# A change to a kernel

A Trainium2 kernel in raw Bass. Each change is traced through the code before it is run; then its result is given, and at the end why.

## The kernel

This version passes the check below. Parts that the changes do not touch are left out, as marked.

~~~python
import numpy as np
import concourse.bass as bass
from concourse import mybir
from concourse.alu_op_type import AluOpType as ALU
from contextlib import ExitStack
P = 128
BLOCKS_PER_GROUP = 4
TABLES = 2
Y_RING = 16
SUM_LAG = 3
NEG_SLOPE = 0.2
LN_EPS = 1e-5
DENOM_EPS = 1e-10
LOWEST = -3.0e38
def build_program(nc, xT, x, src_cols, dst_cols, src_row, dst_row, eT, w_cols,
                  W0, b0, W1, b1, W2, b2, Wg, Wcat, WcatT, a_src, a_dst, out):
    f32, f32r, bf16, i32 = mybir.dt.float32, mybir.dt.float32r, mybir.dt.bfloat16, mybir.dt.int32
    ACT, AX = mybir.ActivationFunctionType, mybir.AxisListType
    D, N = xT.shape
    E = src_row.shape[0]
    H0, H1, OUT = W0.shape[1], W1.shape[1], W2.shape[1]
    HEADS, HD = a_src.shape[0], a_src.shape[1]
    DK = D // P
    NT = -(-N // P)
    NB = -(-E // P)
    NG = -(-NB // BLOCKS_PER_GROUP)
    GE = BLOCKS_PER_GROUP * P
    HE, HW = GE // 2, P // 2
    rest = E % GE
    assert rest == 0 or rest > HE
    NPAIR = -(-NB // 2)
# ... lines 32 to 34 left out
    KS = S1[2] + R1
# ... lines 36 to 38 left out
    Q = P // 4
    H1Q = 2 * P + 2 * Q
    R2 = H1 - H1Q
    HC = C2 * P
    DUPS = ((H1, H1Q, R2), (2 * P + 3 * Q, 2 * P + Q, Q))
    BIAS = 2 * Q + R2
    assert C2 == 3 and 0 < R2 and 2 * R2 <= Q and R2 + 2 <= Q
    AW = OUT + 2
    BW = OUT + HEADS
    TR = (NT + 1) * P
    TC = 5
    NC = -(-NT // TC)
    TQ = NT * HEADS
    ZERO_ROW = NG * P
    ACC0 = ZERO_ROW + P
    HROWS = ACC0 + TR
    assert D % P == 0 and N + P <= TR and TQ <= P and HEADS == 4
    assert 0 < R1 <= 32 and NG <= P and Y_RING % TABLES == 0
    def rows_of_tile(t):
        return min(P, N - t * P)
    def rows_of_block(b):
        return min(P, E - b * P)
    def blocks_of_group(g):
        return range(g * BLOCKS_PER_GROUP, min((g + 1) * BLOCKS_PER_GROUP, NB))
    def blocks_of_pair(q):
        return range(2 * q, min(2 * q + 2, NB))
    def pairs_of_group(g):
        return range(2 * g, min(2 * g + 2, NPAIR))
    def pairs(g):
        return list(pairs_of_group(g)) if 0 <= g < NG else []
    def edges_of_group(g):
        return min(GE, E - g * GE)
    def k1(c):
        return P if c < F1 else R1
    def k2(m):
        return min(K2, H1 - m * K2)
    def same_rows(blocks):
        full = [b for b in blocks if rows_of_block(b) == P]
        return [r for r in (full, [b for b in blocks if rows_of_block(b) < P]) if r]
    ctx = ExitStack()
    with ctx:
        def sb(name, shape, dt=f32, scope=ctx):
            return scope.enter_context(nc.sbuf_tensor(name, shape, dt))
        def sem(name):
            return ctx.enter_context(nc.semaphore(name))
        TA = nc.dram_tensor("TA", [N, H0], f32).ap()
        TB = nc.dram_tensor("TB", [N + P, 2 * H0], f32).ap()
        TB2 = TB.rearrange("n (k d) -> (n k) d", k=2)
        HT = nc.dram_tensor("HT", [N, BW], f32).ap()
        DT = nc.dram_tensor("DT", [N, HEADS], f32).ap()
        RD = nc.dram_tensor("RD", [1, E], bf16).ap()
        RL = nc.dram_tensor("RL", [1, E], bf16).ap()
        accA = [nc.dram_tensor(f"accA{k}", [TR, AW], f32).ap() for k in range(TABLES)]
        HB = nc.dram_tensor("HB", [HROWS, BW], f32).ap()
# ... lines 93 to 108 left out
        ENDS = 5
# ... lines 110 to 114 left out
        mv = sb("mv", [P, NT, 2])
        std = sb("std", [P, NT])
        rstd = sb("rstd", [P, NT])
        shift = sb("shift", [P, NT])
        eps = sb("eps", [P, 1])
        zeros = sb("zeros", [P, BW])
        sa = ExitStack()
        GAR, TWR, RLR = 4, 2, 4
        GA = sb("GA", [P, GAR * BLOCKS_PER_GROUP, H0], f32r, sa)
        src_f = sb("src_f", [P, NB], f32, sa)
        src_t = sb("src_t", [P, NB], f32, sa)
        dup = sb("dup", [P, NB], f32, sa)
        to_a = sb("to_a", [P, NB], i32, sa)
# ... lines 128 to 163 left out
        TW = sb("TW", [P, TWR, 2, H0], f32r, sa)
# ... lines 165 to 181 left out
        EQR = 3 * BLOCKS_PER_GROUP
# ... lines 183 to 185 left out
        sc, s1, s2 = ExitStack(), ExitStack(), ExitStack()
# ... lines 187 to 192 left out
        part_f = sb("part_f", [P, 2, NG], f32, sc)
        win_tile = sb("win_tile", [P, NG], f32, sc)
        keep = sb("keep", [P, NG], f32, sc)
        steps = sb("steps", [P, 2, NG], f32, sc)
        worst = sb("worst", [P, 3], f32, sc)
        outside = sb("outside", [1, 1], i32, sc)
        in_tile = sb("in_tile", [P, NG, NT], bf16, sc)
        reached = sb("reached", [P, NT, NG], bf16, sc)
        n_f = sb("n_f", [P, NT], f32, sc)
        base_f = sb("base_f", [P, 1], f32, sc)
        passed = sb("passed", [P, NT], f32, sc)
        there = sb("there", [P, NT], f32, sc)
        row_f = sb("row_f", [P, NT], f32, sc)
        row_i = sb("row_i", [P, NT], i32, sc)
        node = sb("node", [P, NT, HEADS], f32, sc)
        ADC = 14
# ... lines 209 to 221 left out
        Wc = sb("Wc", [P, DK, OUT + 2 * HEADS], f32, sc)
        TSR = 2
        tab = sb("tab", [P, TSR, TABLES, TC, AW], f32, s1)
        XTR = 4
        x1T = sb("x1T", [P, XTR, DK, P], f32, s1)
        WcT = sb("WcT", [P, DK, OUT], f32, s1)
        ablk = sb("ablk", [P, DK, 2 * HEADS], f32, s1)
        hst = sb("hst", [P, 4, BW], f32, s1)
        s1.close()
        HGR = 12
        Hg = sb("Hg", [P, HGR * BLOCKS_PER_GROUP, BW], f32, sc)
        REMG = 2
        rem = sb("rem", [P, 2, REMG * GE], bf16, s2)
        HOTR = 4
        hot = sb("hot", [P, HOTR, GE], bf16, s2)
        XBR = 3
# ... lines 238 to 241 left out
        HISTR = 8
# ... lines 243 to 280 left out
        bank = [ctx.enter_context(nc.psum_tensor(f"bank{i}", [P, 512], f32)) for i in range(8)]
        PT, PL1, PG, P2, PY = bank[0:2], bank[2:4], bank[4], bank[5], bank[6:8]
        PAD, PTOP, PS = bank[0:2], bank[2:4], bank[4:8]
        iota_p, node_p = bank[2][:, P:2 * P], bank[3][:, P:P + NT * HEADS].rearrange("p (t h) -> p t h", h=HEADS)
        GH = BLOCKS_PER_GROUP * HEADS
        def weight_p(g):
            return bank[2][:, 2 * P + g % XBR * GH:2 * P + (g % XBR + 1) * GH].rearrange("p (k h) -> p k h", h=HEADS)
        s_const = sem("s_const")
        s_dc = sem("s_dc")
# ... lines 290 to 337 left out
        s_Yc = sem("s_Yc")
        s_scA = [sem(f"s_scA{i}") for i in range(TABLES)]
        s_xn = sem("s_xn")
# ... lines 341 to 355 left out
        s_wa = sem("s_wa")
        s_wac = sem("s_wac")
# ... lines 358 to 360 left out
        s_hc = sem("s_hc")
        s_ht = [sem(f"s_ht{i}") for i in range(4)]
# ... lines 363 to 374 left out
        s_win = sem("s_win")
        s_xb = sem("s_xb")
        s_S = sem("s_S")
        s_dk = sem("s_dk")
        s_carry = sem("s_carry")
        s_hd = [sem(f"s_hd{i}") for i in range(HISTR)]
        s_st = sem("s_st")
        s_fin = [sem(f"s_fin{i}") for i in range(NC)]
        s_factor = sem("s_factor")
        s_den = sem("s_den")
        s_b2 = sem("s_b2")
        s_vw = sem("s_vw")
        s_vl = sem("s_vl")
# ... lines 388 to 394 left out
        VPE, VACT = 4, 4
        VPE1, VACT1 = VPE * NB + 2 * NT, VACT * NB + 4 * NT
        VW = C1 + 2 * C2 + 5
        whole = E // GE
        GROUP_ROWS = [r for r in ((0, whole // 16 * 16, GE), (whole // 16 * 16, whole, GE), (whole, NG, E % GE))
                      if r[0] < r[1] and r[2]]
        RDS = 2 * len(GROUP_ROWS)
        PARTS = 4
        tiles_per_part = -(-NT // PARTS)
        part_of_tile = [t // tiles_per_part for t in range(NT)]
        def part_cols(i):
            return slice(i * tiles_per_part * P, min((i + 1) * tiles_per_part * P, N))
        assert NG % REMG == 0 and NG % ADC == 0 and HGR > 3
        def ring_total(ring, slot, n):
            return 16 * len([i for i in range(n) if i % ring == slot])
        def pieces(t):
            n = rows_of_tile(t)
            return [r for r in ((0, n // 16 * 16), (n // 16 * 16, n)) if r[0] < r[1]]
        def stores(ring, slot):
            return 16 * sum(len(pieces(t)) for t in range(slot, NT, ring))
        def group_arrivals(ring, g):
            return 16 * sum(len(blocks_of_group(i)) for i in range(g % ring, g + 1, ring))
        def wait_stage_n0(eng):
            for k in range(N0R):
                eng.wait_ge(s_ta[k], stores(N0R, k))
                eng.wait_ge(s_tb[k], stores(N0R, k))
            eng.wait_ge(s_rd, 16 * RDS)
            eng.wait_ge(s_pad, 16)
            eng.wait_ge(s_wl, 4)
        def wait_stage_a(eng):
            for k in range(TABLES):
                eng.wait_ge(s_scA[k], ring_total(TABLES, k, NB))
        def tiles_of_chunk(c):
            return range(c * TC, min((c + 1) * TC, NT))
        def load_tables(eng, chunks):
            for c in chunks:
                tiles = tiles_of_chunk(c)
                if c >= TSR:
                    eng.wait_ge(s_res, tiles_of_chunk(c - TSR)[-1] + 1)
                for k, table in enumerate(accA):
                    eng.dma_start(tab[:, c % TSR, k, 0:len(tiles), :],
                                  table[tiles[0] * P:(tiles[-1] + 1) * P, :].rearrange("(t p) d -> p t d", p=P))\
                       .then_inc(s_tab[c % TSR], 16)
        def chunk_arrivals(c):
            return 16 * TABLES * len(range(c % TSR, c + 1, TSR))
        def wait_windows_stored(eng):
            for k in range(HISTR):
                eng.wait_ge(s_hd[k], ring_total(HISTR, k, NG))
        def if_outside(eng):
            eng.wait_ge(s_dc, DC["outside"])
            return eng.If(eng.value_load(outside[0:1, 0:1], min_val=0, max_val=1))
        block = ctx.enter_context(nc.Block())
        DC, B2 = {}, {}
        @block.vector
        def _(dve):
            dc = [0]
            def const(ins, name=None):
                dc[0] += 1
                ins.then_inc(s_dc, 1)
                dve.wait_ge(s_dc, dc[0])
                DC[name] = dc[0]
            def lo(o, full, hi):
                return dve.tensor_tensor(o, full, hi.bitcast(f32), ALU.subtract)
            const(dve.memset(zeros[:, :], 0.0), "zeros")
# ... lines 459 to 474 left out
            def x_lo(i):
                dve.wait_ge(s_xh, i + 1)
                lo(xTl[:, :, part_cols(i)], xTf[:, :, part_cols(i)], xTh[:, :, part_cols(i)]).then_inc(s_xl, 1)
            def receiver_lo(t):
                n = rows_of_tile(t)
                dve.wait_ge(s_n0b, t + 1)
                lo(stB[0:n, t % N0R, 1, :], bank[t % 8][0:n, 0:H0], stB[0:n, t % N0R, 0, :]).then_inc(s_n0l, 1)
# ... lines 482 to 516 left out
            def sender_bias(t):
                n = rows_of_tile(t)
                dve.wait_ge(s_n0, NT + t + 1)
                if t >= N0R:
                    dve.wait_ge(s_ta[t % N0R], 16 * (t // N0R))
                dve.tensor_tensor(stA[0:n, t % N0R, :], bank[(NT + t) % 8][0:n, 0:H0], b0b[0:n, :], ALU.add)\
                    .then_inc(s_n0a, 1)
# ... lines 524 to 550 left out
            def window_hot(g):
                n = edges_of_group(g)
                dve.wait_ge(s_rel[g % RLR], 16 * (g // RLR + 1))
                if g >= TWR:
                    dve.wait_ge(s_T, C1 * (g - TWR + 1))
                dve.tensor_scalar(hot1[:, g % TWR, 0:n], rel[:, g % RLR, 0:n], half_f[:, :], None,
                                  ALU.is_equal).then_inc(s_hot1, 1)
            def h1_lo(g, c):
                u, n = C1 * g + c, edges_of_group(g)
                dve.wait_ge(s_h1h, u + 1)
                if c < F1:
                    last = lo(h1l[:, g % 2, c, 0:n], h1f[:, c, 0:n], h1h[:, g % 2, c, 0:n])
                else:
                    last = lo(h1s[S1[1]:S1[1] + R1, g % 2, 0:n], h1f[0:R1, c, 0:n], h1s[0:R1, g % 2, 0:n])
                last.then_inc(s_h1l, 1)
            def h2_lo(g, m):
                u, n = C2 * g + m, edges_of_group(g)
                dve.wait_ge(s_h2h, u + 1)
                k = min(P, H1 - m * P)
                lo(h2l[0:k, g % 2, m, 0:n], h2f[0:k, m, 0:n], h2h[0:k, g % 2, m, 0:n]).then_inc(s_h2l, 1)
            def edge_lo(g):
                n = edges_of_group(g)
                dve.wait_ge(s_eh, g + 1)
                lo(el[:, g % 2, 0:n], ef[:, g % 2, 0:n], eh[:, g % 2, 0:n]).then_inc(s_el, 1)
            def multiply(q):
                k, n = len(blocks_of_pair(q)), rows_of_block(2 * q)
                dve.wait_ge(s_L2, q + 1)
                dve.wait_ge(s_gate, q + 1)
                if q >= 2:
                    dve.wait_ge(s_ml, q - 1)
                dve.tensor_tensor(mf[0:n, q % 2, 0:k, :].rearrange("p i d -> p (i d)"), P2[0:n, 0:k * OUT],
                                  gate[0:n, q % 2, 0:k, :].rearrange("p i d -> p (i d)"), ALU.mult).then_inc(s_mul, 1)
            def gated_lo(q):
                k, n = len(blocks_of_pair(q)), rows_of_block(2 * q)
                dve.wait_ge(s_mh, q + 1)
                lo(ml[0:n, q % 2, 0:k, 0:OUT], mf[0:n, q % 2, 0:k, :], mh[0:n, q % 2, 0:k, 0:OUT]).then_inc(s_ml, 1)
# ... lines 587 to 623 left out
            for s in range(-2, NG + 1):
# ... lines 625 to 649 left out
                if 0 <= s + 1 < NG:
                    h1_lo(s + 1, 2)
                    h1_lo(s + 1, 3)
            def row_stats(tiles, base):
                for t in tiles:
                    n = rows_of_tile(t)
                    dve.wait_ge(s_res, base + t + 1)
                    dve.bn_stats(stats[0:n, t, :], xn[0:n, t, :]).then_inc(s_stat, 1)
                for t in tiles:
                    n = rows_of_tile(t)
                    dve.wait_ge(s_stat, base + t + 1)
                    dve.bn_aggr(mv[0:n, t, :], stats[0:n, t, :]).then_inc(s_mv, 1)
            def mean_residual(c):
                tiles = tiles_of_chunk(c)
                k, t0 = len(tiles), tiles[0]
                dve.wait_ge(s_tab[c % TSR], chunk_arrivals(c))
                rows = tab[:, c % TSR, :, 0:k, :]
                dve.tensor_tensor(rows[:, 0], rows[:, 0], rows[:, 1], ALU.add).then_inc(s_sum, 1)
                dve.wait_ge(s_sum, c + 1)
                dve.tensor_scalar(cden[:, t0:t0 + k, 0:1], rows[:, 0, :, OUT:OUT + 1], 1.0, None, ALU.max)\
                    .then_inc(s_cden, 1)
                dve.wait_ge(s_cden, c + 1)
                dve.reciprocal(cinv[:, t0:t0 + k, 0:1], cden[:, t0:t0 + k, 0:1]).then_inc(s_cinv, 1)
                dve.wait_ge(s_cinv, c + 1)
                for j, t in enumerate(tiles):
                    n = rows_of_tile(t)
                    dve.scalar_tensor_tensor(xn[0:n, t, :], rows[0:n, 0, j, 0:OUT], cinv[0:n, t, 0:1],
                                             xn[0:n, t, :], ALU.mult, ALU.add).then_inc(s_res, 1)
                row_stats(tiles, 0)
            def norm_factors(c, u):
                tiles = tiles_of_chunk(c)
                v = slice(tiles[0], tiles[-1] + 1)
                dve.wait_ge(s_std, u + 1)
                dve.reciprocal(rstd[:, v], std[:, v]).then_inc(s_rstd, 1)
                dve.wait_ge(s_rstd, u + 1)
                dve.scalar_tensor_tensor(shift[:, v], mv[:, v, 0], -1.0, rstd[:, v], ALU.mult, ALU.mult)\
                    .then_inc(s_shift, 1)
            wait_stage_a(dve)
            const(dve.memset(ablk[:, :, :], 0.0), "ablk")
            const(dve.memset(node[:, :, :], 0.0), "node clear")
            dve.wait_ge(s_xn, 48)
            for c in range(NC):
                mean_residual(c)
                if c >= 1:
                    norm_factors(c - 1, c - 1)
            norm_factors(NC - 1, NC - 1)
            low = low_all[:, 0, :]
            const(dve.tensor_single_scalar(part_i[:, 0, :], low_i[:, :], P.bit_length() - 1, ALU.logical_shift_right))
            const(dve.tensor_single_scalar(part_i[:, 1, :], low_i[:, :], P - 1, ALU.bitwise_and))
            const(dve.tensor_copy(part_f[:, :, :], part_i[:, :, :]))
            const(dve.scalar_tensor_tensor(win_tile[:, :], part_f[:, 1, :], p_f[:, :], part_f[:, 0, :], ALU.is_gt, ALU.add))
            const(dve.memset(keep[:, 0:1], 0.0))
# ... lines 702 to 708 left out
            const(dve.tensor_reduce(worst[:, 1:2], steps[:, 1, 1:NG], AX.X, ALU.max))
            const(dve.scalar_tensor_tensor(worst[:, 2:3], worst[:, 1:2], float(P), worst[:, 0:1], ALU.mult, ALU.max))
            const(dve.tensor_scalar(outside[:, :], worst[0:1, 2:3], float(P), None, ALU.is_ge), "outside")
            const(dve.memset(neg_m[:, 0:1], -LOWEST), "no maximum")
            if rows_of_block(NB - 1) < P:
                const(dve.memset(score[:, NB - 1, :], LOWEST))
            dve.wait_ge(s_hc, NT)
            const(dve.tensor_copy(iota_p, iota_row[:, :]))
            const(dve.tensor_copy(node_p, node[:, :, :]))
            def window_scores(k):
                v = slice(k * ADC, (k + 1) * ADC)
                const(dve.tensor_tensor(picked[:, :, :, :],
                                        node_p.rearrange("p t h -> p h t").unsqueeze(1).to_broadcast([P, ADC, HEADS, NT]),
                                        in_tile[:, v, :].unsqueeze(2).to_broadcast([P, ADC, HEADS, NT]), ALU.mult))
                const(dve.tensor_reduce(ad_w[:, v, :], picked[:, :, :, :], AX.X, ALU.add))
                const(dve.tensor_copy(ad_p[:, 0, v, :], ad_w[:, v, :]))
                const(dve.tensor_tensor(ad_rest[:, :, :], ad_w[:, v, :], ad_p[:, 0, v, :], ALU.subtract))
                const(dve.tensor_copy(ad_p[:, 1, v, :], ad_rest[:, :, :]))
                dve.tensor_tensor(ad_p[:, 2, v, :], ad_rest[:, :, :], ad_p[:, 1, v, :], ALU.subtract).then_inc(s_adw, 1)
            def one_hot(g):
                n, load = edges_of_group(g), g // REMG
                if g % REMG == 0:
                    dve.wait_ge(s_rem[load % 2], 16 * (load // 2 + 1))
                if g >= HOTR:
                    dve.wait_ge(s_ad, g - HOTR + 1)
                a = (g % REMG) * GE
                dve.tensor_scalar(hot[:, g % HOTR, 0:n], rem[:, load % 2, a:a + n], p_f[:, :], None,
                                  ALU.is_equal).then_inc(s_hot, 1)
            def window_rows(g):
                if g >= XBR:
                    dve.wait_ge(s_S, g - XBR + 1)
                for run in same_rows(blocks_of_group(g)):
                    n, b, k = rows_of_block(run[0]), run[0], len(run)
                    j = b % BLOCKS_PER_GROUP
                    last = dve.tensor_tensor(in_window[0:n, g % XBR, j:j + k, :],
                                             iota_p[0:n].unsqueeze(1).to_broadcast([n, k, P]),
                                             rem_c[0:n, b:b + k].unsqueeze(2).to_broadcast([n, k, P]), ALU.is_equal)
                last.then_inc(s_win, 1)
# ... lines 747 to 777 left out
            def running_maximum(g):
                dve.wait_ge(s_sp, g + 1)
                if g >= 2:
                    dve.wait_ge(s_nm, g - 1)
                dve.tensor_reduce(top_g[:, g % 2:g % 2 + 1], PTOP[g % 2][:, 0:P], AX.X, ALU.max).then_inc(s_mg, 1)
                dve.wait_ge(s_mg, g + 1)
                if g >= 1:
                    dve.wait_ge(s_nm, g)
                dve.scalar_tensor_tensor(neg_m[:, g + 1:g + 2], top_g[:, g % 2:g % 2 + 1], -1.0, neg_m[:, g:g + 1],
                                         ALU.mult, ALU.min).then_inc(s_nm, 1)
            def weigh(o, rows, weights, n, k):
                return dve.tensor_tensor(o.rearrange("p k (h d) -> p k h d", d=HD),
                                         rows.rearrange("p k (h d) -> p k h d", d=HD),
                                         weights.unsqueeze(3).to_broadcast([n, k, HEADS, HD]), ALU.mult)
            def weighted_rows(g):
                dve.wait_ge(s_ex, g + 1)
                for run in same_rows(blocks_of_group(g)):
                    n, b, k = rows_of_block(run[0]), run[0], len(run)
                    j, r = b % BLOCKS_PER_GROUP, b % (HGR * BLOCKS_PER_GROUP)
                    last = weigh(xb[0:n, g % XBR, j:j + k, 0:OUT], Hg[0:n, r:r + k, 0:OUT],
                                 weight_p(g)[0:n, j:j + k], n, k)
                last.then_inc(s_xb, 1)
# ... lines 800 to 847 left out
            def step(ins, name=None):
                b2[0] += 1
                ins.then_inc(s_b2, 1)
                dve.wait_ge(s_b2, b2[0])
                B2[name] = b2[0]
            with if_outside(dve):
                dve.wait_ge(s_S, NG)
                dve.wait_ge(s_ad, NG)
                dve.wait_ge(s_carry, NG)
                dve.wait_ge(s_ht[0], stores(4, 0))
                dve.wait_ge(s_ht[1], stores(4, 1))
                dve.wait_ge(s_ht[2], stores(4, 2))
                dve.wait_ge(s_ht[3], stores(4, 3))
                dve.wait_ge(s_st, 32)
                wait_windows_stored(dve)
                step(dve.tensor_copy(srcf_u[:, :], src_c[:, :]), "enter")
                step(dve.tensor_scalar(srct_u[:, :], srcf_u[:, :], trash[:, :], None, ALU.subtract))
                step(dve.memset(m_u[:, OUT:OUT + 1], 1.0))
                step(dve.memset(m_u[:, OUT + 1:AW], 0.0))
                step(dve.memset(h2_u[k2(C2 - 1) // 32 * 32:K2, C2 - 1, :], 1.0), "ones")
# ... lines 868 to 950 left out
                def attended(j):
                    return bank[3 * (c % 2) + j // 2][:, j % 2 * OUT:(j % 2 + 1) * OUT]
# ... lines 953 to 968 left out
        def _(sp):
# ... lines 970 to 1013 left out
            def clear(rows, width, cleared):
                k = rows.shape[0] // P
                sp.dma_start(rows.rearrange("(t p) d -> p t d", p=P),
                             zeros[:, 0:width].unsqueeze(1).to_broadcast([P, k, width])).then_inc(cleared, 16)
            def load_window(g):
                n = edges_of_group(g)
                if g >= RLR:
                    sp.wait_ge(s_hot1, g - RLR + 1)
                sp.dma_start(rel[:, g % RLR, 0:n], RL[0, g * GE:g * GE + n].partition_broadcast(P))\
                  .then_inc(s_rel[g % RLR], 16)
                for i in range(2):
                    first = sp.value_load(low2_i[0:1, i, g:g + 1], min_val=0, max_val=2 * (N - 1))
                    if g >= TWR and i == 0:
                        sp.wait_ge(s_T, C1 * (g - TWR + 1))
                    sp.dma_start(TW[:, g % TWR, i, :].bitcast(f32), TB2[bass.ds(first, P), :]).then_inc(s_tw[g % TWR], 16)
            sp.wait_ge(s_n0, 2 * NT)
            for k in range(N0R):
# ... lines 1031 to 1036 left out
            for g in range(NG):
# ... lines 1038 to 1053 left out
                if g == 6:
                    sp.dma_start(w_c[:, :], w_cols).then_inc(s_xn, 16)
            sp.wait_ge(s_T, C1 * NG)
            full = (N // P) * P
            sp.dma_start(xn[:, 0:N // P, :], x[0:full, :].rearrange("(t p) d -> p t d", p=P)).then_inc(s_xn, 16)
            sp.dma_start(xn[0:N - full, N // P, :], x[full:N, :]).then_inc(s_xn, 16)
            wait_stage_a(sp)
            load_tables(sp, range(TSR))
            sp.dma_start(Wc[:, :, 0:OUT], Wcat.rearrange("(k p) n -> p k n", p=P)).then_inc(s_ldc, 16)
            sp.dma_start(WcT[:, :, :], WcatT.rearrange("(k p) n -> p k n", p=P)).then_inc(s_ldc, 16)
            sp.wait_ge(s_dc, DC["ablk"])
            for h in range(HEADS):
                k, r = divmod(h * HD, P)
                sp.dma_start(ablk[r:r + HD, k, h:h + 1], a_src[h, :, :]).then_inc(s_ldc, 16)
                sp.dma_start(ablk[r:r + HD, k, HEADS + h:HEADS + h + 1], a_dst[h, :, :]).then_inc(s_ldc, 16)
            load_tables(sp, range(TSR, NC))
            for t in range(NT):
                n = rows_of_tile(t)
                sp.wait_ge(s_hc, t + 1)
                for r, e in pieces(t):
                    sp.dma_start(HT[t * P + r:t * P + e, :], hst[r:e, t % 4, :]).then_inc(s_ht[t % 4], 16)
            sp.wait_ge(s_hc, NT)
            full = N // P
            sp.dma_start(DT[0:full * P, :].rearrange("(t p) h -> p t h", p=P), node[:, 0:full, :]).then_inc(s_st, 16)
            sp.dma_start(DT[full * P:N, :], node[0:N - full * P, full, :]).then_inc(s_st, 16)
            def load_remainders(i):
                a, n = i * REMG * GE, min(REMG * GE, E - i * REMG * GE)
                if i >= 2:
                    sp.wait_ge(s_hot, (i - 1) * REMG)
                sp.dma_start(rem[:, i % 2, 0:n], RD[0, a:a + n].partition_broadcast(P)).then_inc(s_rem[i % 2], 16)
            load_remainders(0)
# ... lines 1085 to 1091 left out
            with if_outside(sp):
# ... lines 1093 to 1104 left out
                full = (N // P) * P
                sp.dma_start(xn[:, 0:N // P, :], x[0:full, :].rearrange("(t p) d -> p t d", p=P)).then_inc(s_vw, 16)
                sp.dma_start(xn[0:N - full, N // P, :], x[full:N, :]).then_inc(s_vw, 16)
                for b in range(NB):
                    n = rows_of_block(b)
# ... lines 1110 to 1115 left out
                for t in range(NT + 1):
                    if t >= 1:
                        n = rows_of_tile(t - 1)
                        sp.wait_ge(s_vact, VACT * NB + 4 * t)
                        sp.dma_start(HT[(t - 1) * P:(t - 1) * P + n, :], hst_u[0:n, :]).then_inc(s_vht, 16)
                    if t < NT:
                        sp.dma_start(tab_u[:, :], accA[0][t * P:(t + 1) * P, :]).then_inc(s_vl, 16)
                full = N // P
                sp.dma_start(DT[0:full * P, :].rearrange("(t p) h -> p t h", p=P), node[:, 0:full, :]).then_inc(s_vht, 16)
                sp.dma_start(DT[full * P:N, :], node[0:N - full * P, full, :]).then_inc(s_vht, 16)
                sp.wait_ge(s_vht, 16 * NT + 32)
                for b in range(NB):
                    n = rows_of_block(b)
                    if b >= 1:
                        sp.wait_ge(s_b2, B2[("duplicates", b - 1)])
                    sp.dma_start(dst_u[:, 0:n], dst_row[b * P:b * P + n].partition_broadcast(P)).then_inc(s_vl, 16)
                sp.wait_ge(s_vs, 32 * NB)
            sp.wait_ge(s_st, 32)
            for t in range(NT):
                n = rows_of_tile(t)
                sp.wait_ge(s_x1, NT + t + 1)
                for r, e in pieces(t):
                    sp.dma_start(out[t * P + r:t * P + e, :], xn[r:e, t, :]).then_inc(s_out, 16)
            sp.wait_ge(s_out, stores(1, 0))
        @block.gpsimd
        def _(pool):
# ... lines 1142 to 1146 left out
            def add_to_table(table, rows, sums):
                return pool.indirect_dma_start(
                    out=table, out_offset=bass.IndirectOffsetOnAxis(ap=rows, axis=0), in_=sums, in_offset=None,
                    compute_op=ALU.add)
            def gather_a(b, g):
                n = rows_of_block(b)
                pool.indirect_dma_start(
                    out=GA[0:n, b % (GAR * BLOCKS_PER_GROUP), :].bitcast(f32), out_offset=None, in_=TA,
                    in_offset=bass.IndirectOffsetOnAxis(ap=src_c[0:n, b:b + 1], axis=0)).then_inc(s_ga[g % GAR], 16)
            def scatter_a(b):
                n = rows_of_block(b)
                pool.wait_ge(s_Yc, b + 1)
                if b >= TABLES:
                    pool.wait_ge(s_scA[b % TABLES], 16 * (b // TABLES))
                add_to_table(accA[b % TABLES], to_a[0:n, b:b + 1], ystage[0:n, b % Y_RING, 0:AW])\
                    .then_inc(s_scA[b % TABLES], 16)
# ... lines 1163 to 1174 left out
                        scatter_a(blocks_of_group(behind)[j])
            def gather_h_rows(b, slot, landed):
                n = rows_of_block(b)
                pool.indirect_dma_start(
                    out=Hg[0:n, slot, :], out_offset=None, in_=HT,
                    in_offset=bass.IndirectOffsetOnAxis(ap=src_c[0:n, b:b + 1], axis=0)).then_inc(landed, 16)
            for k in range(4):
                pool.wait_ge(s_ht[k], stores(4, k))
            for g in range(NG):
                if g >= HGR:
                    pool.wait_ge(s_xb, g - HGR + 1)
                for b in blocks_of_group(g):
                    gather_h_rows(b, b % (HGR * BLOCKS_PER_GROUP), s_hg[g % HGR])
            wait_windows_stored(pool)
            pool.wait_ge(s_zrow, 48)
            pool.wait_ge(s_dc, DC["rows"])
            with if_outside(pool):
                pool.wait_ge(s_b2, B2["enter"])
                for b in range(NB):
# ... lines 1194 to 1196 left out
                    pool.indirect_dma_start(
                        out=GA_u[0:n, :], out_offset=None, in_=TA,
                        in_offset=bass.IndirectOffsetOnAxis(ap=src_c[0:n, b:b + 1], axis=0)).then_inc(s_vg, 16)
                    pool.indirect_dma_start(
                        out=GB_u[0:n, :], out_offset=None, in_=TB,
                        in_offset=bass.IndirectOffsetOnAxis(ap=dst_c[0:n, b:b + 1], axis=0)).then_inc(s_vg, 16)
                    pool.wait_ge(s_vact, VACT * (b + 1))
                    pool.wait_ge(s_b2, B2[("to", b)])
# ... lines 1205 to 1212 left out
                for b in range(NB):
# ... lines 1214 to 1217 left out
                    pool.indirect_dma_start(
                        out=ad_u[0:n, :], out_offset=None, in_=DT,
                        in_offset=bass.IndirectOffsetOnAxis(ap=dst_c[0:n, b:b + 1], axis=0)).then_inc(s_vg, 16)
                pool.wait_ge(s_b2, B2["top"])
                pool.partition_all_reduce(top_all[:, :], top[:, :], P, bass.bass_isa.ReduceOp.max).then_inc(s_top, 1)
                for b in range(NB):
                    n = rows_of_block(b)
# ... lines 1225 to 1230 left out
                        pool.wait_ge(s_vs, 16 * (NB + b))
                    add_to_table(HB, to_u[0:n, :], hist[0:n, 0, :]).then_inc(s_vs, 16)
                pool.wait_ge(s_vs, 32 * NB)
            for t in range(NT):
                pool.indirect_dma_start(
                    out=fin[:, t, :], out_offset=None, in_=HB,
                    in_offset=bass.IndirectOffsetOnAxis(ap=row_i[:, t:t + 1], axis=0)).then_inc(s_fin[t // TC], 16)
        @block.tensor
        def _(pe):
            def split_product(o, lh, ll, rh, rl, first, last):
                pe.matmul(o, lh, rh, start=first, stop=False)
                pe.matmul(o, lh, rl, start=False, stop=False)
                return pe.matmul(o, ll, rh, start=False, stop=last)
# ... lines 1244 to 1264 left out
            for u in range(4, 2 * NT):
                if u == 7:
                    pe.wait_ge(s_dc, DC["low"])
                node_part(u)
            def first_hidden(g, c):
# ... lines 1270 to 1301 left out
            def gate_pair(g, q):
                pe.wait_ge(s_el, g + 1)
                if q >= 1:
                    pe.wait_ge(s_gate, q)
                for i, b in enumerate(blocks_of_pair(q)):
                    n, a = rows_of_block(b), (b - g * BLOCKS_PER_GROUP) * P
                    last = split_product(PG[0:n, i * OUT:(i + 1) * OUT], eh[:, g % 2, a:a + n],
                                         el[:, g % 2, a:a + n], Wgh[:, :], Wgl[:, :], True, True)
                last.then_inc(s_G, 1)
# ... lines 1311 to 1325 left out
            def block_sums(b):
                n, q = rows_of_block(b), b // 2
                pe.wait_ge(s_ml, q + 1)
                pe.wait_ge(s_eq, b + 1)
                if b >= 2:
                    pe.wait_ge(s_Yc, b - 1)
                o = PY[b % 2][0:n, 0:AW]
                pe.matmul(o, eqA[0:n, b % EQR, 0:n], mh[0:n, q % 2, b % 2, :], start=True, stop=False)
                pe.matmul(o, eqA[0:n, b % EQR, 0:n], ml[0:n, q % 2, b % 2, :], start=False, stop=True)\
                    .then_inc(s_Y, 1)
# ... lines 1336 to 1338 left out
            def pair_sums(g, i):
                for q in pairs(g)[i:i + 1]:
                    for b in blocks_of_pair(q):
                        block_sums(b)
            for s in range(-1, NG + 2):
                if s == 0:
                    pe.wait_ge(s_dc, DC["ones"])
                if 0 <= s < NG:
                    hidden2(s, 0)
# ... lines 1348 to 1363 left out
                if 0 <= s < NG:
                    hidden2(s, 2)
            pe.wait_ge(s_Yc, NB)
            pe.wait_ge(s_ldc, 16 * (2 + 2 * HEADS))
            for i in range(DK):
                for k in range(DK):
                    last = pe.matmul(bank[0][:, i * 8:i * 8 + 2 * HEADS], WcT[:, k, i * P:(i + 1) * P],
                                     ablk[:, k, :], start=k == 0, stop=k == DK - 1)
            last.then_inc(s_wa, 1)
            pe.wait_ge(s_wac, 1)
            def x1_transposes(t):
                n = rows_of_tile(t)
                pe.wait_ge(s_x1, t + 1)
                if t >= 4:
                    pe.wait_ge(s_x1c, t - 3)
                for k in range(DK):
                    last = pe.transpose(bank[4 + t % 4][:, k * P:k * P + n], xn[0:n, t, k * P:(k + 1) * P],
                                        ident[0:n, 0:n])
                last.then_inc(s_x1t, 1)
            def node_products(t):
                n = rows_of_tile(t)
                pe.wait_ge(s_x1c, t + 1)
                if t >= 4:
                    pe.wait_ge(s_hc, t - 3)
                for k in range(DK):
                    last = pe.matmul(bank[t % 4][0:n, 0:OUT + 2 * HEADS], x1T[:, t % XTR, k, 0:n], Wc[:, k, :],
                                     start=k == 0, stop=k == DK - 1)
                last.then_inc(s_H, 1)
            for t in range(NT + 2):
# ... lines 1393 to 1396 left out
            def destination_scores(g):
                pe.wait_ge(s_hot, g + 1)
                pe.wait_ge(s_adw, g // ADC + 1)
                if g >= 2:
                    pe.wait_ge(s_sc, 3 * (g - 2) + 1)
                for j, b in enumerate(blocks_of_group(g)):
                    n = rows_of_block(b)
                    for part in range(3):
                        last = pe.matmul(PAD[g % 2][0:n, j * HEADS:(j + 1) * HEADS], hot[:, g % HOTR, j * P:j * P + n],
                                         ad_p[:, part, g, :], start=part == 0, stop=part == 2)
                last.then_inc(s_ad, 1)
            def spread_maxima(g):
                pe.wait_ge(s_topc, 2 * g + 2)
                if g >= 2:
                    pe.wait_ge(s_mg, g - 1)
                pe.matmul(PTOP[g % 2][:, 0:P], ones[:, :], diag[:, g % 2, :], start=True, stop=True).then_inc(s_sp, 1)
            def window_sums(g):
                pe.wait_ge(s_win, g + 1)
                pe.wait_ge(s_xb, g + 1)
                if g >= 4:
                    pe.wait_ge(s_carry, g - 3)
                for j, b in enumerate(blocks_of_group(g)):
                    n = rows_of_block(b)
                    last = pe.matmul(PS[g % 4][:, 0:BW], in_window[0:n, g % XBR, j, :], xb[0:n, g % XBR, j, :],
                                     start=j == 0, stop=b == blocks_of_group(g)[-1])
                last.then_inc(s_S, 1)
            pe.wait_ge(s_hc, NT)
            pe.wait_ge(s_x1c, NT)
            for i in range(-2, NG):
# ... lines 1426 to 1431 left out
            with if_outside(pe):
                pe.wait_ge(s_b2, B2["ones"])
                pe.wait_ge(s_vw, 16 * VW)
                for b in range(NB):
# ... lines 1436 to 1448 left out
                    for m in range(C2):
                        k = k2(m) + (m == C2 - 1)
                        pe.matmul(bank[4][0:n, 0:OUT], h2_u[0:k, m, 0:n], W2u[0:k, m, :], start=m == 0, stop=m == C2 - 1)
                    pe.matmul(bank[5][0:n, 0:OUT], e_u[:, 0:n], Wgu[:, :], start=True, stop=True).then_inc(s_vpe, 1)
                    pe.wait_ge(s_b2, B2[("gated", b)])
                    pe.matmul(bank[6][0:n, 0:AW], eq_u[0:n, 0:n], m_u[0:n, :], start=True, stop=True).then_inc(s_vpe, 1)
                for t in range(NT):
                    n = rows_of_tile(t)
# ... lines 1457 to 1465 left out
                for b in range(NB):
# ... lines 1467 to 1470 left out
                    pe.matmul(bank[0][0:n, 0:BW], in_window[0:n, 0, 0, 0:n], xb[0:n, 0, 0, :],
                              start=True, stop=True).then_inc(s_vpe, 1)
        def rows_copy(act, copy, t):
            n = rows_of_tile(t)
            act.wait_ge(s_H, t + 1)
            if t >= 4:
                act.wait_ge(s_ht[t % 4], 16 * (t // 4))
            copy(node[0:n, t, :], bank[t % 4][0:n, BW:BW + HEADS])
            copy(hst[0:n, t % 4, :], bank[t % 4][0:n, 0:BW]).then_inc(s_hc, 1)
        @block.scalar
        def _(act):
            def copy(o, i):
                return act.activation(o, i, ACT.Copy)
            act.wait_ge(s_w0, 16)
            copy(W0h[:, :, :], W0f[:, :, :]).then_inc(s_wh, 1)
# ... lines 1486 to 1506 left out
            def tanh1(g, c):
                u, n = C1 * g + c, edges_of_group(g)
                act.wait_ge(s_T, u + 1)
                if g >= 1:
                    act.wait_ge(s_h1l, u - C1 + 1)
                act.activation(h1f[0:k1(c), c, 0:n], PT[u % 2][0:k1(c), 0:n], ACT.Tanh).then_inc(s_tanh1, 1)
            def h1_hi(g, c):
                u, n = C1 * g + c, edges_of_group(g)
                act.wait_ge(s_tanh1, u + 1)
                if g >= 2:
                    act.wait_ge(s_L1, C2 * (g - 1))
                if c < F1:
                    last = copy(h1h[:, g % 2, c, 0:n], h1f[:, c, 0:n])
                else:
                    for r in (S1[0], S1[2]):
                        last = copy(h1s[r:r + R1, g % 2, 0:n], h1f[0:R1, c, 0:n])
                last.then_inc(s_h1h, 1)
            def h1_chunks(g, chunks):
                for c in chunks:
                    tanh1(g, c)
                for c in chunks:
                    h1_hi(g, c)
# ... lines 1529 to 1541 left out
            def edge_hi(g):
                n = edges_of_group(g)
                act.wait_ge(s_e[g % 2], 16 * (g // 2 + 1))
                if g >= 2:
                    act.wait_ge(s_G, 2 * (g - 1))
                copy(eh[:, g % 2, 0:n], ef[:, g % 2, 0:n]).then_inc(s_eh, 1)
            def gate_copy(q):
                act.wait_ge(s_G, q + 1)
                if q >= 2:
                    act.wait_ge(s_mul, q - 1)
                k, n = len(blocks_of_pair(q)), rows_of_block(2 * q)
                copy(gate[0:n, q % 2, 0:k, :].rearrange("p i d -> p (i d)"), PG[0:n, 0:k * OUT]).then_inc(s_gate, 1)
            def gated_hi(q):
                act.wait_ge(s_mul, q + 1)
                if q >= 2:
                    act.wait_ge(s_Y, 2 * (q - 1))
                k, n = len(blocks_of_pair(q)), rows_of_block(2 * q)
                copy(mh[0:n, q % 2, 0:k, 0:OUT], mf[0:n, q % 2, 0:k, :]).then_inc(s_mh, 1)
            def sums_copy(b, banks, width, done, landed, tables, copied):
                n = rows_of_block(b)
                act.wait_ge(done, b + 1)
                if b >= Y_RING:
                    act.wait_ge(landed[b % tables], 16 * ((b - Y_RING) // tables + 1))
                copy(ystage[0:n, b % Y_RING, 0:width], banks[b % len(banks)][0:n, 0:width]).then_inc(copied, 1)
            wait_stage_n0(act)
            act.wait_ge(s_dc, DC["ones"])
            def pair_copies(g, i):
                for q in pairs(g)[i:i + 1]:
                    for b in blocks_of_pair(q):
                        sums_copy(b, PY, AW, s_Y, s_scA, TABLES, s_Yc)
# ... lines 1572 to 1585 left out
                for q in pairs(s - 1)[1:2]:
                    gate_copy(q)
                    gated_hi(q)
                pair_copies(s - 1, 0)
                if s + 1 < NG:
                    h1_chunks(s + 1, (2, 3))
            wait_stage_a(act)
            act.wait_ge(s_wa, 1)
            copy(Wc[:, :, OUT:OUT + 2 * HEADS],
                 bank[0][:, 0:DK * 8].rearrange("p (i c) -> p i c", c=8)).then_inc(s_wac, 1)
            act.wait_ge(s_dc, DC["node clear"])
            def deviations(c, u):
                tiles = tiles_of_chunk(c)
                v = slice(tiles[0], tiles[-1] + 1)
                act.wait_ge(s_mv, NT * (u // NC) + tiles[-1] + 1)
                act.activation(std[:, v], mv[:, v, 1], ACT.Sqrt, bias=eps[:, :]).then_inc(s_std, 1)
            def normalise(c, u):
                act.wait_ge(s_shift, u + 1)
                for t in tiles_of_chunk(c):
                    n = rows_of_tile(t)
                    act.activation(xn[0:n, t, :], xn[0:n, t, :], ACT.Identity, bias=shift[0:n, t:t + 1],
                                   scale=rstd[0:n, t:t + 1]).then_inc(s_x1, 1)
            deviations(0, 0)
            for t in range(NT):
                if t % TC == 0:
                    if t // TC + 1 < NC:
                        deviations(t // TC + 1, t // TC + 1)
                    normalise(t // TC, t // TC)
                n = rows_of_tile(t)
                act.wait_ge(s_x1t, t + 1)
                if t >= XTR:
                    act.wait_ge(s_H, t - XTR + 1)
                copy(x1T[:, t % XTR, :, 0:n],
                     bank[4 + t % 4][:, 0:DK * P].rearrange("p (k r) -> p k r", r=P)[:, :, 0:n]).then_inc(s_x1c, 1)
                if t >= 2:
                    rows_copy(act, copy, t - 2)
            rows_copy(act, copy, NT - 2)
            rows_copy(act, copy, NT - 1)
            act.wait_ge(s_dc, DC["no maximum"])
            for g in range(NG):
                act.wait_ge(s_nm, g + 1)
# ... lines 1627 to 1689 left out
_INS = ["xT", "x", "src_cols", "dst_cols", "src_row", "dst_row", "eT", "w_cols", "W0", "b0", "W1", "b1",
        "W2", "b2", "Wg", "Wcat", "WcatT", "a_src", "a_dst"]
def kernel(x, src, dst, edge_attr_128, edge_weight, L0_gnn_W0, L0_gnn_b0, L0_gnn_W1, L0_gnn_b1, L0_gnn_W2,
# ... lines 1693 to 1695 left out
    def columns(v):
        v = np.asarray(v)
        full = np.zeros(-(-v.shape[0] // P) * P, v.dtype)
        full[:v.shape[0]] = v
        return full.reshape(-1, P).T
    W = np.asarray(L1_gnn_W)
# ... lines 1702 to 1709 left out
    for name in _INS:
        a = np.ascontiguousarray(laid[name])
        arrays[f"in_{name}"] = a
        args.append(nc.dram_tensor(f"in_{name}", a.shape, mybir.dt.from_np(a.dtype), kind="ExternalInput").ap())
    args.append(nc.dram_tensor("out_0", np.asarray(x).shape, mybir.dt.float32, kind="ExternalOutput").ap())
# ... lines 1715 to 1718 left out
~~~

## The check

Each version is built for the chip and then run in the instruction-level simulator with its race detector on. The run must end, and the outputs must be finite and agree with the reference within bounds. A version can fail by a data race, a semaphore race, a deadlock, NaN or inf, wrong values, a read of memory that it has not written, or a refusal by the build. The simulator fills memory that was never written with NaN and refuses most reads of bytes that still belong to an earlier tile.

## Change 1, to the kernel above

~~~diff
--- before.py
+++ after.py
@@ -46,8 +46,9 @@
     AW = OUT + 2
     BW = OUT + HEADS
     TR = (NT + 1) * P
-    TC = 5
-    NC = -(-NT // TC)
+    CHUNKS = [range(a, b) for a, b in zip((0, 3, 8, 13, 18, 22), (3, 8, 13, 18, 22, NT))]
+    NC = len(CHUNKS)
+    TC = max(len(tiles) for tiles in CHUNKS)
     TQ = NT * HEADS
     ZERO_ROW = NG * P
     ACC0 = ZERO_ROW + P
@@ -118,6 +119,7 @@
         shift = sb("shift", [P, NT])
         eps = sb("eps", [P, 1])
         zeros = sb("zeros", [P, BW])
+        warm = sb("warm", [P, 1])
         sa = ExitStack()
         GAR, TWR, RLR = 4, 2, 4
         GA = sb("GA", [P, GAR * BLOCKS_PER_GROUP, H0], f32r, sa)
@@ -196,8 +198,8 @@
         steps = sb("steps", [P, 2, NG], f32, sc)
         worst = sb("worst", [P, 3], f32, sc)
         outside = sb("outside", [1, 1], i32, sc)
+        reached = sb("reached", [P, NT, NG], bf16, sc)
         in_tile = sb("in_tile", [P, NG, NT], bf16, sc)
-        reached = sb("reached", [P, NT, NG], bf16, sc)
         n_f = sb("n_f", [P, NT], f32, sc)
         base_f = sb("base_f", [P, 1], f32, sc)
         passed = sb("passed", [P, NT], f32, sc)
@@ -226,7 +228,7 @@
         x1T = sb("x1T", [P, XTR, DK, P], f32, s1)
         WcT = sb("WcT", [P, DK, OUT], f32, s1)
         ablk = sb("ablk", [P, DK, 2 * HEADS], f32, s1)
-        hst = sb("hst", [P, 4, BW], f32, s1)
+        hst = sb("hst", [P, 4, BW + HEADS], f32, s1)
         s1.close()
         HGR = 12
         Hg = sb("Hg", [P, HGR * BLOCKS_PER_GROUP, BW], f32, sc)
@@ -378,7 +380,7 @@
         s_dk = sem("s_dk")
         s_carry = sem("s_carry")
         s_hd = [sem(f"s_hd{i}") for i in range(HISTR)]
-        s_st = sem("s_st")
+        s_nd = sem("s_nd")
         s_fin = [sem(f"s_fin{i}") for i in range(NC)]
         s_factor = sem("s_factor")
         s_den = sem("s_den")
@@ -425,7 +427,7 @@
             for k in range(TABLES):
                 eng.wait_ge(s_scA[k], ring_total(TABLES, k, NB))
         def tiles_of_chunk(c):
-            return range(c * TC, min((c + 1) * TC, NT))
+            return CHUNKS[c]
         def load_tables(eng, chunks):
             for c in chunks:
                 tiles = tiles_of_chunk(c)
@@ -684,15 +686,7 @@
                 dve.wait_ge(s_rstd, u + 1)
                 dve.scalar_tensor_tensor(shift[:, v], mv[:, v, 0], -1.0, rstd[:, v], ALU.mult, ALU.mult)\
                     .then_inc(s_shift, 1)
-            wait_stage_a(dve)
-            const(dve.memset(ablk[:, :, :], 0.0), "ablk")
-            const(dve.memset(node[:, :, :], 0.0), "node clear")
-            dve.wait_ge(s_xn, 48)
-            for c in range(NC):
-                mean_residual(c)
-                if c >= 1:
-                    norm_factors(c - 1, c - 1)
-            norm_factors(NC - 1, NC - 1)
+            dve.wait_ge(s_Yc, NB)
             low = low_all[:, 0, :]
             const(dve.tensor_single_scalar(part_i[:, 0, :], low_i[:, :], P.bit_length() - 1, ALU.logical_shift_right))
             const(dve.tensor_single_scalar(part_i[:, 1, :], low_i[:, :], P - 1, ALU.bitwise_and))
@@ -712,7 +706,17 @@
             const(dve.memset(neg_m[:, 0:1], -LOWEST), "no maximum")
             if rows_of_block(NB - 1) < P:
                 const(dve.memset(score[:, NB - 1, :], LOWEST))
+            wait_stage_a(dve)
+            const(dve.memset(ablk[:, :, :], 0.0), "ablk")
+            const(dve.memset(node[:, :, :], 0.0), "node clear")
+            dve.wait_ge(s_xn, 48)
+            for c in range(NC):
+                mean_residual(c)
+                if c >= 1:
+                    norm_factors(c - 1, c - 1)
+            norm_factors(NC - 1, NC - 1)
             dve.wait_ge(s_hc, NT)
+            dve.wait_ge(s_nd, NT)
             const(dve.tensor_copy(iota_p, iota_row[:, :]))
             const(dve.tensor_copy(node_p, node[:, :, :]))
             def window_scores(k):
@@ -858,7 +862,6 @@
                 dve.wait_ge(s_ht[1], stores(4, 1))
                 dve.wait_ge(s_ht[2], stores(4, 2))
                 dve.wait_ge(s_ht[3], stores(4, 3))
-                dve.wait_ge(s_st, 32)
                 wait_windows_stored(dve)
                 step(dve.tensor_copy(srcf_u[:, :], src_c[:, :]), "enter")
                 step(dve.tensor_scalar(srct_u[:, :], srcf_u[:, :], trash[:, :], None, ALU.subtract))
@@ -1071,11 +1074,7 @@
                 n = rows_of_tile(t)
                 sp.wait_ge(s_hc, t + 1)
                 for r, e in pieces(t):
-                    sp.dma_start(HT[t * P + r:t * P + e, :], hst[r:e, t % 4, :]).then_inc(s_ht[t % 4], 16)
-            sp.wait_ge(s_hc, NT)
-            full = N // P
-            sp.dma_start(DT[0:full * P, :].rearrange("(t p) h -> p t h", p=P), node[:, 0:full, :]).then_inc(s_st, 16)
-            sp.dma_start(DT[full * P:N, :], node[0:N - full * P, full, :]).then_inc(s_st, 16)
+                    sp.dma_start(HT[t * P + r:t * P + e, :], hst[r:e, t % 4, 0:BW]).then_inc(s_ht[t % 4], 16)
             def load_remainders(i):
                 a, n = i * REMG * GE, min(REMG * GE, E - i * REMG * GE)
                 if i >= 2:
@@ -1130,7 +1129,6 @@
                         sp.wait_ge(s_b2, B2[("duplicates", b - 1)])
                     sp.dma_start(dst_u[:, 0:n], dst_row[b * P:b * P + n].partition_broadcast(P)).then_inc(s_vl, 16)
                 sp.wait_ge(s_vs, 32 * NB)
-            sp.wait_ge(s_st, 32)
             for t in range(NT):
                 n = rows_of_tile(t)
                 sp.wait_ge(s_x1, NT + t + 1)
@@ -1178,6 +1176,12 @@
                 pool.indirect_dma_start(
                     out=Hg[0:n, slot, :], out_offset=None, in_=HT,
                     in_offset=bass.IndirectOffsetOnAxis(ap=src_c[0:n, b:b + 1], axis=0)).then_inc(landed, 16)
+            pool.wait_ge(s_dc, DC["node clear"])
+            for t in range(NT):
+                n = rows_of_tile(t)
+                pool.wait_ge(s_hc, t + 1)
+                pool.tensor_copy(node[0:n, t, :], hst[0:n, t % 4, BW:BW + HEADS]).then_inc(s_nd, 1)
+            pool.wait_ge(s_nd, NT)
             for k in range(4):
                 pool.wait_ge(s_ht[k], stores(4, k))
             for g in range(NG):
@@ -1234,7 +1238,7 @@
             for t in range(NT):
                 pool.indirect_dma_start(
                     out=fin[:, t, :], out_offset=None, in_=HB,
-                    in_offset=bass.IndirectOffsetOnAxis(ap=row_i[:, t:t + 1], axis=0)).then_inc(s_fin[t // TC], 16)
+                    in_offset=bass.IndirectOffsetOnAxis(ap=row_i[:, t:t + 1], axis=0)).then_inc(s_fin[[t in tiles for tiles in CHUNKS].index(True)], 16)
         @block.tensor
         def _(pe):
             def split_product(o, lh, ll, rh, rl, first, last):
@@ -1370,7 +1374,6 @@
                     last = pe.matmul(bank[0][:, i * 8:i * 8 + 2 * HEADS], WcT[:, k, i * P:(i + 1) * P],
                                      ablk[:, k, :], start=k == 0, stop=k == DK - 1)
             last.then_inc(s_wa, 1)
-            pe.wait_ge(s_wac, 1)
             def x1_transposes(t):
                 n = rows_of_tile(t)
                 pe.wait_ge(s_x1, t + 1)
@@ -1383,6 +1386,8 @@
             def node_products(t):
                 n = rows_of_tile(t)
                 pe.wait_ge(s_x1c, t + 1)
+                if t == 0:
+                    pe.wait_ge(s_wac, 1)
                 if t >= 4:
                     pe.wait_ge(s_hc, t - 3)
                 for k in range(DK):
@@ -1475,8 +1480,8 @@
             act.wait_ge(s_H, t + 1)
             if t >= 4:
                 act.wait_ge(s_ht[t % 4], 16 * (t // 4))
-            copy(node[0:n, t, :], bank[t % 4][0:n, BW:BW + HEADS])
-            copy(hst[0:n, t % 4, :], bank[t % 4][0:n, 0:BW]).then_inc(s_hc, 1)
+                act.wait_ge(s_nd, t - 3)
+            copy(hst[0:n, t % 4, :], bank[t % 4][0:n, 0:BW + HEADS]).then_inc(s_hc, 1)
         @block.scalar
         def _(act):
             def copy(o, i):
@@ -1589,11 +1594,8 @@
                 pair_copies(s - 1, 0)
                 if s + 1 < NG:
                     h1_chunks(s + 1, (2, 3))
+            act.activation(warm[:, :], eps[:, :], ACT.Sqrt)
             wait_stage_a(act)
-            act.wait_ge(s_wa, 1)
-            copy(Wc[:, :, OUT:OUT + 2 * HEADS],
-                 bank[0][:, 0:DK * 8].rearrange("p (i c) -> p i c", c=8)).then_inc(s_wac, 1)
-            act.wait_ge(s_dc, DC["node clear"])
             def deviations(c, u):
                 tiles = tiles_of_chunk(c)
                 v = slice(tiles[0], tiles[-1] + 1)
@@ -1607,10 +1609,15 @@
                                    scale=rstd[0:n, t:t + 1]).then_inc(s_x1, 1)
             deviations(0, 0)
             for t in range(NT):
-                if t % TC == 0:
-                    if t // TC + 1 < NC:
-                        deviations(t // TC + 1, t // TC + 1)
-                    normalise(t // TC, t // TC)
+                for c, tiles in enumerate(CHUNKS):
+                    if t == tiles[0]:
+                        if c + 1 < NC:
+                            deviations(c + 1, c + 1)
+                        normalise(c, c)
+                if t == 0:
+                    act.wait_ge(s_wa, 1)
+                    copy(Wc[:, :, OUT:OUT + 2 * HEADS],
+                         bank[0][:, 0:DK * 8].rearrange("p (i c) -> p i c", c=8)).then_inc(s_wac, 1)
                 n = rows_of_tile(t)
                 act.wait_ge(s_x1t, t + 1)
                 if t >= XTR:
~~~

### Trace

**Step 1, the hunks.**
- `CHUNKS` = edges 0, 3, 8, 13, 18, 22, NT; `NC` becomes 6, `TC` the longest chunk.
- New `warm` [P,1].
- `reached` and `in_tile` swap allocation order in `sc`.
- `hst` widens by HEADS columns (s1).
- `s_st` goes, `s_nd` comes.
- `tiles_of_chunk` returns `CHUNKS[c]`.
- DVE: the window constants (`part_i` to the `score` memset) move ahead of `wait_stage_a`, behind `s_Yc >= NB`; the ablk/node/mean block follows; `s_nd >= NT` is added.
- Fallback loses its `s_st` wait.
- SP: HT stores take `hst[..., 0:BW]`; DT stores and the final `s_st` wait go.
- Pool: `node` is copied from `hst`, incrementing `s_nd`; `s_fin` is indexed by chunk.
- PE: the `s_wac` wait moves to `node_products(0)`.
- ACT: one wide copy to `hst`; `warm` activation; Wc copy moves after the first normalise; "node clear" wait goes; chunk starts come from `CHUNKS`.

**Step 2, chunk shapes.** `TQ = NT*HEADS <= P` gives NT <= 32, and the last chunk is 22..NT. NT itself is set by input shapes not printed. For NT up to 27 the last chunk has at most 5 tiles, so TC stays 5 and `tab` keeps its size. The hidden `attention_residual` uses `bank[3*(c%2)+j//2]`, so j = 0..4 touches three banks. A longer last chunk would break that, but chunk starts that end at 22 suggest an NT just above it. `s_fin` has NC semaphores, and the inline index finds tile 0 in 0, tile 7 in 1, tile 22 in 5.

**Step 3, table ring.** `load_tables` chunk 2 waits `s_res >= 3`, chunk 3 waits 8, chunk 4 waits 13, chunk 5 waits 18. `chunk_arrivals`: c=0 is 32, c=2 is 64, c=5 is 96. Slot 0 is overwritten by chunk 2 only after all 3 residuals of chunk 0 have completed. The last reads of slot `rows[:, 0]` are those very residual ops, and the sum that read `rows[:, 1]` came earlier and was waited through `s_sum`. No overlap of two loads on one slot semaphore.

**Step 4, does the chain DVE/ACT/SP/Pool close on itself?** DVE runs mean0, mean1, norm0, mean2, norm1, mean3, norm2. norm0 and norm1 need `s_std` 1 and 2: `deviations(0,0)` and `deviations(1,1)` at t=0, which need only `s_mv` 3 and 8. mean3 gives `s_res` 18, so SP issues chunk 5 and goes on to HT stores with ACT no further than t=0 or so. norm2 needs `s_std >= 3`, given by `deviations(2,2)` at t=3; that waits `s_mv >= 13`, from mean2. ACT reaches t=3 if `s_x1t >= 3`, from tiles 0..2 normalised by chunk 0: yes. At t=6 `rows_copy(4)` waits `s_ht[0] >= 16` and `s_nd >= 1`, both served by then. Last trip: t=22 is the start of chunk 5, whose next deviations is skipped; `normalise(5,5)` waits `s_shift >= 6`, from norm5 after the loop. It drains.

**Step 5, Wc.** PE issues the `s_wa` matmuls into bank 0, then transposes into bank 4 onwards. ACT performs `normalise(0,0)`, waits `s_wa >= 1`, copies bank 0 to Wc, increments `s_wac`. PE at `node_products(0)` waits it before it overwrites bank 0 or reads Wc; products 1, 2... follow on the same in-order stream. The ablk loads behind `s_wa` need DVE's "ablk" const and SP only, neither of which waits on ACT's copy.

**Step 6, hst and node.** PE writes `0:OUT + 2*HEADS` = BW+HEADS columns, exactly what ACT now copies. Pool waits `s_hc >= t+1` and reads `BW:BW+HEADS`; it never touches PSUM. Slot reuse: t=4 waits `s_nd >= 1` and `s_ht[0] >= 16`, t=5 waits `s_nd >= 2`; only the final tile may have two pieces, and nobody reuses its slot. `s_nd` has one producer.
Is `node` cleared before Pool writes it? `pool.wait_ge(s_dc, DC["node clear"])` closes that. Its reader, the `node_p` copy, waits `s_nd >= NT`.
`Hg` lies over the s1 buffers, so could a gather land on hst while Pool still reads it? `pool.wait_ge(s_nd, NT)` stands before the gathers; it is needed, since the Trainium skill's GPSIMD page says consecutive Pool instructions are no barrier between cores.

**Step 7, removed s_st waits.** They guarded `DT` and reads of `node` by DMA. Printed readers of DT sit in the fallback, which stores DT again under `s_vht` and waits `16*NT + 32`. The final SP wait guarded completion of those stores only. Hidden uses of `s_st` are not visible; none of the printed lines keeps the name.

**Step 8, warm.** It reads `eps`, whose memset is not printed (likely in 459 to 474). ACT has by then waited on the last `s_mul`, which DVE raised long after its preamble, each const there being waited on `s_dc`. Nobody else touches `warm`. The removed "node clear" wait also ordered `eps` for `deviations`; `s_mv` does that now. The removed wait on node itself is moot because ACT no longer writes node in this stage.

**Step 9, early window constants.** The new order is `s_Yc >= NB`. At that point every `block_sums` has completed, hence reads of mh, ml, eqA; upstream TW, GA, rel, h1, h2, ef were consumed before. What is still in flight: Pool's last scatters, up to 16 blocks, reading `ystage` and the offsets `to_a`. Do the sc buffers written early (part_i, part_f, win_tile, keep, steps, worst, outside, `neg_m[:, 0:1]`, perhaps in_tile, the last block of score) lie over them? `to_a` follows GA (16*H0*4 bytes) and three [P,NB] buffers. Names in 187 to 192 and 209 to 221 and the place of `ystage` are left out, so the offsets cannot be formed. The swap of two equal-size buffers (NG*NT*2 bytes) moves `in_tile` up and puts `reached` under it; no printed moved line writes `reached`. That fits an address overlap with to_a being avoided, but does not prove it for the others.

**Step 10, values in the moved block.** It reads `low_i`, `p_f`, all made before stage A's end; `low_all` is not altered by the mean block. `DC` indices are assigned in issue order, so "outside", "no maximum", "ablk" and "node clear" keep matching their counts. `neg_m` and `score` are untouched by the mean block. PSUM is not used until `iota_p`, still behind `s_hc >= NT`.

**Step 11, space.** hst grows 4*4*4 = 64 bytes inside s1, below `Hg`'s much larger 48 rows of BW; warm adds 4 bytes, padded a little. The skipped sum is reasonable here.

**Step 12, weighing.** All semaphore chains close in the printed lines. The riskiest new access is the early write of sc buffers against scatters still reading `to_a` and `ystage`; `dve.wait_ge(s_Yc, NB)` closes it for compute readers, and for the DMAs only the layout does. A data race there is the leading alternative. The forecast is that the change passes.

Verdict before the run: it passes the check (chance of passing: 70 in 100).

### Result

The version passed the check. It also gave the right result on a Trainium2 chip.

## Why change 1 passed

A near version failed with a data race:

~~~text
RaceCondition: Single-core race (core 0)
WRITE(Hg) without proper synchronization with prior op READ(hst) which is Pool instruction #814, but this WRITE is only synchronized with Pool instructions through #810. The current op is SDMA packets on SWDGE queue 0 (qPoolDynamic) engines 0,1,2,3,4,5,6,7,8,9,10,11,12,13,14,15 (#808 on engine 0).
Prior Instruction I-34881 :  PL TensorCopy wait:S[s_hc]>=25 out=[dt.float32@node_set+96:[[100, 53], [1, 4]]] in=[dt.float32@hst_set+260:[[1056, 53], [1, 4]]]  update:S[s_nd]++1
[cut]
~~~

From that version to this one:

~~~diff
--- before.py
+++ after.py
@@ -1182,4 +1182,5 @@
                 pool.wait_ge(s_hc, t + 1)
                 pool.tensor_copy(node[0:n, t, :], hst[0:n, t % 4, BW:BW + HEADS]).then_inc(s_nd, 1)
+            pool.wait_ge(s_nd, NT)
             for k in range(4):
                 pool.wait_ge(s_ht[k], stores(4, k))
~~~

The easiest place to break is the handover from `hst` to `Hg`. `s1.close()` frees the bytes of `hst`, and the message shows `Hg` taking bytes that tile 24's copy reads. Pool now reads `hst` itself with `pool.tensor_copy(node[0:n, t, :], hst[0:n, t % 4, BW:BW + HEADS])` and then issues the gathers into `Hg`.

The `s_ht` waits prove that the stores from `hst` landed, and `s_hc` proves ACT's write. Neither proves that Pool's last reads ended. ACT's `act.wait_ge(s_nd, t - 3)` reaches 21 at t = 24, so it covers the copies of tiles 0 to 20 only. The near version's message fits exactly: instruction #814 is the copy of tile 24 (`s_hc>=25`, node offset 96 = 24*4), while the write is ordered only through #810, which is tile 20. Tiles 21 to 24 remain open.

The added `pool.wait_ge(s_nd, NT)` demands all 25 completions before the first gather. The deciding rule comes from the Trainium skill's "GPSIMD Engine Reference": completion gates what waits on the instruction's semaphore and does not hold back the next Pool instruction. The message applies the same rule to a gather's DMA write. The near version on a chip: not run.

The trace in hindsight. The forecast was right. Step 6 decided it: it asked whether a gather could land on `hst` while Pool still reads it, and closed that with `pool.wait_ge(s_nd, NT)`, the very line the near version lacked. One side remark is false: step 2 says that a last chunk longer than 5 tiles would break the bank use, but with `j // 2` a sixth tile (j = 5) still lands in the third bank, and only a seventh would need a fourth. The verdict does not rest on it. The message fixes NT at 25 (node row of 100 elements, 4 per tile), so the last chunk holds 3 tiles and `TC` is 5, which settles step 2's assumption. Step 9 could not form the offsets from the printed lines and left open whether the early writes miss `to_a` and `ystage`; the forecast assumed that they do, and the passing run reports no race there. Step 8's order for `eps` relied on an unprinted memset, and step 7 on unseen uses of `s_st`; the build and run show no fault from either.

To carry over. When an engine gains a read of a buffer whose bytes a later DMA from the same queue will overwrite, check for a wait that covers that read's completion, such as one on its own semaphore at its final count, or an explicit drain. Waits on the buffer's writer or readers on other engines do not cover it, unless those had themselves waited for it.
